# Token-sort and first-norm section of the pairs loop: the gather's waits on the sync engine and the order of work in the GpSimd step

A Trainium2 kernel in raw Bass, reviewed for correctness before it was run.

## The reference

~~~python
import numpy as np
import jax
import jax.numpy as jnp
def _softmax(x, axis=-1):
    return jax.nn.softmax(x, axis=axis)
def _gelu(x):
    return jax.nn.gelu(x, approximate=True)
def _silu(x):
    return jax.nn.silu(x)
def _sigmoid(x):
    return jax.nn.sigmoid(x)
def _layernorm(x, axis=-1, eps=1e-05):
    m = jnp.mean(x, axis=axis, keepdims=True)
    v = jnp.var(x, axis=axis, keepdims=True)
    return (x - m) / jnp.sqrt(v + eps)
def _scatter_add(tgt, idx, src, axis=0):
    return tgt.at[idx].add(src)
def _segment_sum(src, seg, n):
    return jax.ops.segment_sum(src, seg, n)
kernel_name = 'mk_audio_tower_d1_tok_audfeat256_r4_84e5c6'
def setup_inputs(seed: int=0):
    np.random.seed(seed)
    _w = jnp.asarray
    def _rec_inputs():
        import jax
        import jax.numpy as jnp
        _rk = jax.random.key(seed)
        x = -0.000113617 + 0.99993 * jax.random.normal(jax.random.fold_in(_rk, 1), (32, 256, 64), jnp.float32)
        return x
    x = _rec_inputs()
    def _L0_tok_setup():
        import jax, jax.numpy as jnp
        import numpy as np
        RATIO = 0.8
        key = jax.random.key(seed)
        k1, k2 = jax.random.split(key)
        B, N, D = (16, 5000, 64)
        x = jax.random.normal(k1, (B, N, D), dtype=jnp.float32)
        w = jax.random.normal(k2, (D,), dtype=jnp.float32) * (1.0 / np.sqrt(D))
        b = jnp.zeros((1,), dtype=jnp.float32)
        return {'x': x, 'w': w, 'b': b}
    _L0_tok_all = _L0_tok_setup()
    _L0_tok_in = {k: v for k, v in _L0_tok_all.items() if k in ('w', 'b')}
    del _L0_tok_all
    def _L0_attn_setup():
        import jax, jax.numpy as jnp
        import numpy as np
        import math
        B, S, D = (4, 1024, 64)
        key = jax.random.key(seed)
        ks = jax.random.split(key, 9)
        s = 1.0 / math.sqrt(D)
        return {'src': jax.random.normal(ks[0], (B, S, D), dtype=jnp.float32), 'Wq': jax.random.normal(ks[1], (D, D), dtype=jnp.float32) * s, 'bq': jax.random.normal(ks[2], (D,), dtype=jnp.float32) * s, 'Wk': jax.random.normal(ks[3], (D, D), dtype=jnp.float32) * s, 'bk': jax.random.normal(ks[4], (D,), dtype=jnp.float32) * s, 'Wv': jax.random.normal(ks[5], (D, D), dtype=jnp.float32) * s, 'bv': jax.random.normal(ks[6], (D,), dtype=jnp.float32) * s, 'Wo': jax.random.normal(ks[7], (D, D), dtype=jnp.float32) * s, 'bo': jax.random.normal(ks[8], (D,), dtype=jnp.float32) * s}
    _L0_attn_all = _L0_attn_setup()
    _L0_attn_in = {k: v for k, v in _L0_attn_all.items() if k in ('Wq', 'bq', 'Wk', 'bk', 'Wv', 'bv', 'Wo', 'bo')}
    del _L0_attn_all
    def _L0_ffn_setup():
        import jax, jax.numpy as jnp
        import numpy as np
        E = 8
        K = 2
        D = 64
        H = 128
        DOUT = 64
        EPS = 1e-05
        key = jax.random.key(seed)
        ks = jax.random.split(key, 9)
        s = 0.02
        return {'x': jax.random.normal(ks[0], (4, 2048, D), jnp.float32), 'gamma': 1.0 + 0.05 * jax.random.normal(ks[1], (D,), jnp.float32), 'beta': 0.05 * jax.random.normal(ks[2], (D,), jnp.float32), 'Wr': 0.01 * jax.random.normal(ks[3], (D, E), jnp.float32), 'br': jnp.zeros((E,), jnp.float32), 'W1': s * jax.random.normal(ks[4], (E, D, H), jnp.float32), 'b1': s * jax.random.normal(ks[5], (E, H), jnp.float32), 'W2': s * jax.random.normal(ks[6], (E, H, DOUT), jnp.float32), 'b2': s * jax.random.normal(ks[7], (E, DOUT), jnp.float32)}
    _L0_ffn_all = _L0_ffn_setup()
    _L0_ffn_in = {k: v for k, v in _L0_ffn_all.items() if k in ('gamma', 'beta', 'Wr', 'br', 'W1', 'b1', 'W2', 'b2')}
    del _L0_ffn_all
    return {'x': x, 'L0_tok_w': _L0_tok_in['w'], 'L0_tok_b': _L0_tok_in['b'], 'L0_attn_Wq': _L0_attn_in['Wq'], 'L0_attn_bq': _L0_attn_in['bq'], 'L0_attn_Wk': _L0_attn_in['Wk'], 'L0_attn_bk': _L0_attn_in['bk'], 'L0_attn_Wv': _L0_attn_in['Wv'], 'L0_attn_bv': _L0_attn_in['bv'], 'L0_attn_Wo': _L0_attn_in['Wo'], 'L0_attn_bo': _L0_attn_in['bo'], 'L0_ffn_gamma': _L0_ffn_in['gamma'], 'L0_ffn_beta': _L0_ffn_in['beta'], 'L0_ffn_Wr': _L0_ffn_in['Wr'], 'L0_ffn_br': _L0_ffn_in['br'], 'L0_ffn_W1': _L0_ffn_in['W1'], 'L0_ffn_b1': _L0_ffn_in['b1'], 'L0_ffn_W2': _L0_ffn_in['W2'], 'L0_ffn_b2': _L0_ffn_in['b2']}
def reference(x, L0_tok_w, L0_tok_b, L0_attn_Wq, L0_attn_bq, L0_attn_Wk, L0_attn_bk, L0_attn_Wv, L0_attn_bv, L0_attn_Wo, L0_attn_bo, L0_ffn_gamma, L0_ffn_beta, L0_ffn_Wr, L0_ffn_br, L0_ffn_W1, L0_ffn_b1, L0_ffn_W2, L0_ffn_b2):
    import jax
    import jax.numpy as jnp
    def _L0_tok_ref(x, w, b):
        import jax, jax.numpy as jnp
        import numpy as np
        RATIO = 0.8
        B, N, D = x.shape
        scores = jnp.einsum('bnd,d->bn', x, w) + b[0]
        k = max(1, int(N * RATIO))
        top_scores, top_indices = jax.lax.top_k(scores, k)
        gate = jax.nn.sigmoid(top_scores)[..., None]
        selected = jnp.take_along_axis(x, top_indices[..., None], axis=1)
        return selected * gate
    def _L0_attn_ref(src, Wq, bq, Wk, bk, Wv, bv, Wo, bo):
        import jax, jax.numpy as jnp
        import numpy as np
        import math
        B, S, D = (4, 1024, 64)
        q = src @ Wq.T + bq
        k = src @ Wk.T + bk
        v = src @ Wv.T + bv
        row_mask = (q[:, :, 0] != 0) & (k[:, :, 0] != 0)
        mask = row_mask[:, :, None]
        scale = 1.0 / math.sqrt(D)
        scores = jnp.einsum('bid,bjd->bij', q, k) * scale
        scores = jnp.where(mask, scores, jnp.float32(-1000000000.0))
        prob = jax.nn.softmax(scores, axis=-1)
        prob = jnp.where(mask, prob, 0.0)
        out = jnp.einsum('bij,bjd->bid', prob, v)
        return out @ Wo.T + bo
    def _L0_ffn_ref(x, gamma, beta, Wr, br, W1, b1, W2, b2):
        import jax, jax.numpy as jnp
        import numpy as np
        E = 8
        K = 2
        D = 64
        H = 128
        DOUT = 64
        EPS = 1e-05
        mu = jnp.mean(x, axis=-1, keepdims=True)
        var = jnp.mean(jnp.square(x - mu), axis=-1, keepdims=True)
        xn = (x - mu) * jax.lax.rsqrt(var + EPS) * gamma + beta
        logits = jnp.einsum('bsd,de->bse', xn, Wr) + br
        top_vals, top_idx = jax.lax.top_k(logits, K)
        w = jax.nn.softmax(top_vals, axis=-1)
        w_full = jnp.einsum('bsk,bske->bse', w, jax.nn.one_hot(top_idx, E, dtype=w.dtype))
        y = jnp.zeros(x.shape[:-1] + (DOUT,), x.dtype)
        for e in range(E):
            h = jax.nn.gelu(jnp.einsum('bsd,dh->bsh', xn, W1[e]) + b1[e], approximate=False)
            y_e = jnp.einsum('bsh,hd->bsd', h, W2[e]) + b2[e]
            y = y + y_e * w_full[..., e, None]
        return y
    h = _L0_tok_ref(x, L0_tok_w, L0_tok_b)
    h = h + _L0_attn_ref(_layernorm(h, axis=-1), L0_attn_Wq, L0_attn_bq, L0_attn_Wk, L0_attn_bk, L0_attn_Wv, L0_attn_bv, L0_attn_Wo, L0_attn_bo)
    h = h + _L0_ffn_ref(_layernorm(h, axis=-1), L0_ffn_gamma, L0_ffn_beta, L0_ffn_Wr, L0_ffn_br, L0_ffn_W1, L0_ffn_b1, L0_ffn_W2, L0_ffn_b2)
    return h
_drawn_inputs = setup_inputs
def setup_inputs(seed=0):
    import zlib
    import numpy as np
    out = dict(_drawn_inputs(seed))
    spreads = {'L0_ffn_br': (0.0, 0.1)}
    factors = {'L0_attn_bk': 8.0,
     'L0_ffn_gamma': 8.0,
     'L0_ffn_beta': 8.0,
     'L0_ffn_Wr': 3.774,
     'L0_ffn_W1': 2.903,
     'L0_ffn_b1': 8.0,
     'L0_ffn_W2': 2.864,
     'L0_ffn_b2': 2.745}
    for name, (base, spread) in spreads.items():
        noise = np.random.default_rng([zlib.crc32(name.encode()), seed]).standard_normal(out[name].shape)
        drawn = base * np.exp(spread * noise) if base else spread * noise
        out[name] = jnp.asarray(drawn.astype(out[name].dtype))
    for name, factor in factors.items():
        out[name] = (out[name] * factor).astype(out[name].dtype)
    return out
~~~

## The kernel before

This version passed the check below.

Parts that the change does not touch are left out, as marked.

~~~python
import concourse.bass as bass
from concourse import mybir
from concourse.alu_op_type import AluOpType as ALU
from contextlib import ExitStack
def audio_tower_kernel(
    nc: bass.Bass,
    x: bass.AP,
    tok_w: bass.AP,
    tok_b: bass.AP,
    Wq: bass.AP,
    bq: bass.AP,
    Wk: bass.AP,
    bk: bass.AP,
    Wv: bass.AP,
    bv: bass.AP,
    Wo: bass.AP,
    bo: bass.AP,
    gamma: bass.AP,
    beta: bass.AP,
    Wr: bass.AP,
    br: bass.AP,
    W1: bass.AP,
# ... lines 23 to 26 left out
):
# ... lines 28 to 31 left out
    ACT = mybir.ActivationFunctionType
    AX = mybir.AxisListType
    B, N, D = x.shape
    S = out.shape[1]
    P = 128
    T = N // P
    R = 2
    Q = S // R
    NE, HID = W1.shape[0], W1.shape[2]
    PAIRS = B // 2
    UNITS = PAIRS // 2
    TT = 2 * T
    G = 2 * R
    TU = 2 * G
    C = 2 * S
    VX = D + 2
    SCALE = float(D) ** -0.5
    EPS = 1e-5
    x_tiles = x.rearrange("b (t p) d -> p (b t) d", p=P)
    h_sorted = nc.dram_tensor("h_sorted", (B * N, D), fp32).ap()
    h_rows = h_sorted.rearrange("(b n) d -> b n d", b=B)[:, 0:S, :].rearrange("b (p r) d -> p b (r d)", r=R)
    out_rows = out.rearrange("b (p r) d -> p b (r d)", r=R)
    ctx = ExitStack()
    with ctx:
        def sb(name, shape, dt=fp32):
            return ctx.enter_context(nc.sbuf_tensor(name, shape, dt))
        def sem(name):
            return ctx.enter_context(nc.semaphore(name))
# ... lines 60 to 98 left out
        X = sb("X", [P, B * T, D])
        H1 = sb("H1", [Q, PAIRS, G * D])
        xw = sb("xw", [P, TT * D])
        ssum = sb("ssum", [P, TT])
        score = [sb(f"score{i}", [P, TT]) for i in range(2)]
        expneg = sb("expneg", [P, TT])
        gate1 = sb("gate1", [P, TT])
        gate = sb("gate", [P, TT])
        h = [sb(f"h{i}", [P, TT, D]) for i in range(2)]
        greater = sb("greater", [P, 2, (T + 1) * P], bf16)
        rowsum = sb("rowsum", [P, TT])
        ahead = sb("ahead", [P, TT])
        row_of = [sb(f"row_of{i}", [P, TT], i32) for i in range(2)]
        H0 = [sb(f"H0_{i}", [Q, G, D]) for i in range(2)]
        hsum = sb("hsum", [Q, G])
# ... lines 114 to 118 left out
        z = sb("z", [Q, G, D])
        zsplit = [sb(f"zsplit{i}", [Q, G, 2, D], fp32r) for i in range(2)]
        zT = [sb(f"zT{i}", [P, C], fp32r) for i in range(2)]
        qk = [sb(f"qk{i}", [P, C]) for i in range(2)]
# ... lines 123 to 126 left out
        E = [sb(f"E{i}", [Q, G, S]) for i in range(2)]
        den = [sb(f"den{i}", [Q, G]) for i in range(2)]
        ET = [sb(f"ET{i}", [Q, R * S]) for i in range(2)]
        OT = sb("OT", [P, S])
# ... lines 131 to 168 left out
        acc = [sb(f"acc{i}", [P, C]) for i in range(2)]
        y = sb("y", [Q, PAIRS, G, D])
        PS = [ctx.enter_context(nc.psum_tensor(f"PS{i}", [P, 512], fp32)) for i in range(8)]
        srow = PS[0]
        zT_ps = PS[1][:, 0:C]
        qk_ps = PS[2][:, 0:C]
        v_ps, csum_ps = PS[3][0:Q, 0:G * VX], PS[3][:, G * VX:G * VX + TT]
        S_ps = [PS[4], PS[5]]
        ET_ps = [PS[6], PS[7]]
# ... lines 178 to 185 left out
        N_CST, N_ATTN, N_FFN, N_W1 = 3, 12, 9, 2
        pool_prep, pool_cst, pe_prep, act_prep, dve_prep = (
            sem("pool_prep"), sem("pool_cst"), sem("pe_prep"), sem("act_prep"), sem("dve_prep"))
        PRE = 6
        pre = sem("pre")
        expneg_ok, srow_ok, csum_ok = sem("expneg_ok"), sem("srow_ok"), sem("csum_ok")
        CMP, RANK = TT, 2
        cmp_ok, ranked = sem("cmp_ok"), sem("ranked")
        scattered = [sem(f"scattered{i}") for i in range(2)]
        h0_in = [sem(f"h0_in{i}") for i in range(2)]
        NRM = 4
        nrm = sem("nrm")
        hb_ok, sq_ok, rstd_ok, z_ok, zhi_ok, zlo_ok = (
            sem("hb_ok"), sem("sq_ok"), sem("rstd_ok"), sem("z_ok"), sem("zhi_ok"), sem("zlo_ok"))
        zTp_ok, zT_ok = sem("zTp_ok"), sem("zT_ok")
        qkv_ok, qk_ok, k0_ok, v_ok = sem("qkv_ok"), sem("qk_ok"), sem("k0_ok"), sem("v_ok")
        S_ok, max_ok, exp_ok = sem("S_ok"), sem("max_ok"), sem("exp_ok")
        MAX, SCL, FIN = 3, 3, 2
# ... lines 204 to 207 left out
        LN = 5
        ln, usq_ok, urstd_ok, uhi_ok, ulo_ok = (
            sem("ln"), sem("usq_ok"), sem("urstd_ok"), sem("uhi_ok"), sem("ulo_ok"))
        uTp_ok, uT_ok = sem("uTp_ok"), sem("uT_ok")
        lgp_ok = sem("lgp_ok")
        TOP = 23
        top, tanh_ok = sem("top"), sem("tanh_ok")
        mTp_ok, mT_ok = sem("mTp_ok"), sem("mT_ok")
        mbp_ok, mb_ok = sem("mbp_ok"), sem("mb_ok")
        hidp_ok, hid_ok, yp_ok, ye_ok, acc_ok = (
            sem("hidp_ok"), sem("hid_ok"), sem("yp_ok"), sem("ye_ok"), sem("acc_ok"))
        backB_ok, y_ok = sem("backB_ok"), sem("y_ok")
        stored = sem("stored")
        block = ctx.enter_context(nc.Block())
        def item(half, j, lag, count):
            m = half + (j - lag) // 2
            n = 2 * half + (j - lag)
            if isinstance(half, int) and not 0 <= n < count:
                return None
            return n, m, (j - lag) % 2
        A_LAG, B_LAG = 8, 3
        def run_a(eng, step):
            for s in range(A_LAG):
                step(s // 2, s % 2)
            with eng.Fori(A_LAG // 2, PAIRS // 2) as half:
                step(half, 0)
                step(half, 1)
            for s in range(PAIRS, PAIRS + A_LAG):
                step(s // 2, s % 2)
        def run_b(eng, step):
            for s in range(B_LAG + 1):
                step(s // 2, s % 2)
            with eng.Fori((B_LAG + 1) // 2, UNITS // 2) as half:
                step(half, 0)
                step(half, 1)
            for s in range(UNITS, UNITS + B_LAG):
                step(s // 2, s % 2)
        def first(n, k=1):
            return isinstance(n, int) and n < k
        @block.sync
        def _(sp):
            cuts = [0, 1, 2, 4, PAIRS]
            sp.dma_start(X[:, 0:TT, :], x_tiles[:, 0:TT, :]).then_inc(x_in[0], 16)
            sp.dma_start(w_bc[:, :], tok_w.partition_broadcast(P)).then_inc(cst_in, 16)
            sp.dma_start(b_col[:, :], tok_b.partition_broadcast(P)).then_inc(cst_in, 16)
            sp.dma_start(bo_bc[:, :], bo.partition_broadcast(P)).then_inc(cst_in, 16)
            for i in (1, 2):
                a, b = TT * cuts[i], TT * cuts[i + 1]
                sp.dma_start(X[:, a:b, :], x_tiles[:, a:b, :]).then_inc(x_in[i], 16)
            for i in range(2):
                sp.dma_start(wqk_nat[:, i, :], Wq).then_inc(attn_in, 16)
                sp.dma_start(wqk_nat[:, 2 + i, :], Wk).then_inc(attn_in, 16)
                sp.dma_start(wv_nat[:, i, :], Wv).then_inc(attn_in, 16)
            sp.dma_start(wo_nat[:, :], Wo).then_inc(attn_in, 16)
            sp.dma_start(bqk_col[0:D, :], bq.unsqueeze(1)).then_inc(attn_in, 16)
            sp.dma_start(bqk_col[D:P, :], bk.unsqueeze(1)).then_inc(attn_in, 16)
            sp.dma_start(bv_col[:, :], bv.unsqueeze(1)).then_inc(attn_in, 16)
            sp.dma_start(vbias[:, D:D + 1], bq[0:1].partition_broadcast(Q)).then_inc(attn_in, 16)
            sp.dma_start(vbias[:, D + 1:VX], bk[0:1].partition_broadcast(Q)).then_inc(attn_in, 16)
            a, b = TT * cuts[3], TT * cuts[4]
            sp.dma_start(X[:, a:b, :], x_tiles[:, a:b, :]).then_inc(x_in[3], 16)
            for i in range(2):
                rows = slice(i * D, (i + 1) * D)
                sp.dma_start(gamma_col[rows, :], gamma.unsqueeze(1)).then_inc(ffn_in, 16)
                sp.dma_start(wr_raw[rows, :], Wr).then_inc(ffn_in, 16)
                sp.dma_start(b2_nat[:, i * D:(i + 1) * D], b2).then_inc(ffn_in, 16)
                sp.dma_start(w1_raw[rows, :, :], W1.rearrange("e d h -> d e h")).then_inc(w1_in, 16)
            sp.dma_start(br_bc[:, :], br.partition_broadcast(Q)).then_inc(ffn_in, 16)
            sp.dma_start(beta_col[:, :], beta.unsqueeze(1)).then_inc(ffn_in, 16)
            sp.dma_start(b1_nat[:, :], b1).then_inc(ffn_in, 16)
            sp.dma_start(w2_sb[:, :, :], W2.rearrange("e h d -> h e d")).then_inc(w1_in, 16)
            def step_a(half, j):
                it = item(half, j, 2, PAIRS)
                if it:
                    n, m, i = it
                    if not first(n, 2):
                        sp.wait_ge(nrm, NRM * (n - 2) + 2)
                        sp.wait_ge(hb_ok, n - 1)
                    sp.wait_ge(scattered[i], 16 * TT * (m + 1))
                    sp.dma_start(H0[i][:, :, :].rearrange("p (b r) d -> p b (r d)", b=2),
                                 h_rows[:, bass.ds(2 * n, 2), :]).then_inc(h0_in[i], 16)
            run_a(sp, step_a)
            def step_b(half, j):
                it = item(half, j, 3, UNITS)
                if it:
                    n, m, i = it
                    sp.wait_ge(y_ok, n + 1)
                    sp.dma_start(out_rows[:, bass.ds(4 * n, 4), :],
                                 y[:, bass.ds(2 * n, 2), :, :].rearrange("p c (b r) d -> p (c b) (r d)", r=R))\
                        .then_inc(stored, 16)
            run_b(sp, step_b)
            sp.wait_ge(stored, 16 * UNITS)
        @block.gpsimd
        def _(pool):
            pool.memset(ident[:, :], 0.0).then_inc(pool_prep, 1)
            pool.memset(later[:, :], 1.0).then_inc(pool_prep, 1)
            pool.memset(ones_bf[:, :], 1.0).then_inc(pool_prep, 1)
            pool.memset(neg_half[:, :], -0.5).then_inc(pool_prep, 1)
            pool.wait_ge(pool_prep, 4)
            pool.affine_select(out=ident[:, :], in_=ident[:, :], compare_op=ALU.not_equal, fill=1.0,
                               base=0, pattern=[[-1, P]], channel_multiplier=1).then_inc(pool_prep, 1)
            pool.affine_select(out=later[:, :], in_=later[:, :], compare_op=ALU.is_gt, fill=0.0,
                               base=0, pattern=[[1, T * P]], channel_multiplier=-1).then_inc(pool_prep, 1)
            pool.iota(row_index[:, :], pattern=[[N, B], [P, T]], base=0, channel_multiplier=1,
                      allow_small_or_imprecise_dtypes=True).then_inc(pool_prep, 1)
            pool.iota(falling[:, :], pattern=[[-1, NE]], base=NE, channel_multiplier=0,
                      allow_small_or_imprecise_dtypes=True).then_inc(pool_prep, 1)
            for i in range(2):
                pool.memset(k0[i][:, :], 0.0).then_inc(pool_prep, 1)
                pool.memset(mT[i][:, :].bitcast(fp32), 0.0).then_inc(pool_prep, 1)
            pool.memset(pick[:, :, :, :], 0.0).then_inc(pool_prep, 1)
            pool.wait_ge(pool_prep, POOL_PREP - 2)
            for part in range(2):
                pool.affine_select(out=pick[:, :, :, :], in_=pick[:, :, :, :], compare_op=ALU.not_equal,
                                   fill=1.0, base=-2 * NE * part, pattern=[[-1, NE], [-NE, 2], [0, D]],
                                   channel_multiplier=1).then_inc(pool_prep, 1)
                pool.wait_ge(pool_prep, POOL_PREP - 1 + part)
            pool.wait_ge(cst_in, 16 * N_CST)
            def step_a(half, j):
                it = item(half, j, 4, PAIRS)
                if it:
                    n, m, i = it
                    pool.wait_ge(zhi_ok, n + 1)
                    pool.tensor_tensor(zsplit[i][:, :, 1, :], z[:, :, :], zsplit[i][:, :, 0, :], ALU.subtract)\
                        .then_inc(zlo_ok, 1)
                it = item(half, j, 3, PAIRS)
                if it:
                    n, m, i = it
                    pool.wait_ge(h0_in[i], 16 * (m + 1))
                    pool.wait_ge(pool_prep, POOL_PREP)
                    pool.tensor_tensor(H1[:, bass.ds(n, 1), :].rearrange("p a (g d) -> p (a g) d", d=D),
                                       H0[i][:, :, :], bo_bc[0:Q, None, :].to_broadcast([Q, G, D]), ALU.add)\
                        .then_inc(hb_ok, 1)
                it = item(half, j, 1, PAIRS)
                if it:
                    n, m, i = it
                    pool.wait_ge(pre, PRE * (n + 1))
                    pool.wait_ge(ranked, RANK * (n + 1))
                    pool.wait_ge(pool_prep, POOL_PREP)
                    for t in range(TT):
                        pool.indirect_dma_start(
                            out=h_sorted[:, :],
                            out_offset=bass.IndirectOffsetOnAxis(ap=row_of[i][:, t:t + 1], axis=0),
                            in_=h[i][:, t, :], in_offset=None).then_inc(scattered[i], 16)
                it = item(half, j, 3, PAIRS)
                if it:
                    n, m, i = it
                    if not first(n):
                        pool.wait_ge(z_ok, n)
                    pool.wait_ge(nrm, NRM * (n + 1))
                    pool.tensor_tensor(rstd[:, :], hvar_eps[:, :], neg_half[:, 0:G], ALU.pow).then_inc(rstd_ok, 1)
            run_a(pool, step_a)
            def step_b(half, j):
                nxt, main = item(half, j, 0, UNITS), item(half, j, 2, UNITS)
                for e in range(1, NE):
                    if main:
                        n, m, i = main
                        pool.wait_ge(ye_ok, NE * n + e + 1)
                        if e > 1:
                            pool.wait_ge(acc_ok, (NE - 1) * n + e - 1)
                        pool.tensor_tensor(acc[i][:, :], acc[i][:, :], ye[e % 2][:, :], ALU.add)\
                            .then_inc(acc_ok, 1)
                    if nxt and e == 1:
                        n, m, i = nxt
                        pool.wait_ge(ln, LN * n + 4)
                        pool.tensor_tensor(urstd[:, :], uvar_eps[:, :], neg_half[:, :], ALU.pow)\
                            .then_inc(urstd_ok, 1)
                    if nxt and e == 5:
                        n, m, i = nxt
                        pool.wait_ge(uhi_ok, n + 1)
                        pool.tensor_tensor(usplit[:, :, 1, :], uz[:, :, :], usplit[:, :, 0, :], ALU.subtract)\
                            .then_inc(ulo_ok, 1)
            run_b(pool, step_b)
        @block.scalar
        def _(act):
            act.wait_ge(pe_prep, 1)
            act.activation(wqk_hi[:, :], PS[0][:, 0:2 * D], ACT.Copy).then_inc(act_prep, 1)
            act.activation(woT[:, :], PS[1][0:D, 0:D], ACT.Copy).then_inc(act_prep, 1)
            act.wait_ge(pe_prep, 2)
            act.activation(wvx_hi[:, 0:D], PS[2][:, 0:D], ACT.Copy).then_inc(act_prep, 1)
            act.activation(wvx_hi[:, D:VX], PS[0][:, 0:D + 1:D], ACT.Copy).then_inc(act_prep, 1)
            act.activation(vbias[:, 0:D], PS[2][0:Q, D:2 * D], ACT.Copy).then_inc(act_prep, 1)
            act.wait_ge(dve_prep, 5)
            act.activation(w1_hi[:, :, :], w1_g[:, :, :], ACT.Copy).then_inc(act_prep, 1)
            act.wait_ge(pool_prep, POOL_PREP)
            act.activation(wr_split[:, 0, :], wr_g[:, :], ACT.Copy).then_inc(act_prep, 1)
            act.activation(spread[:, :, :], pick[:, :, :, :].rearrange("p e c d -> p e (c d)"), ACT.Copy)\
                .then_inc(act_prep, 1)
            def step_a(half, j):
                it = item(half, j, 5, PAIRS)
                if it:
                    n, m, i = it
                    act.wait_ge(zTp_ok, n + 1)
                    if not first(n, 2):
                        act.wait_ge(qkv_ok, n - 1)
                    act.activation(zT[i][:, :], zT_ps, ACT.Copy).then_inc(zT_ok, 1)
                it = item(half, j, 4, PAIRS)
                if it:
                    n, m, i = it
                    act.wait_ge(z_ok, n + 1)
                    if not first(n, 2):
                        act.wait_ge(zTp_ok, n - 1)
                        act.wait_ge(zlo_ok, n - 1)
                    act.activation(zsplit[i][:, :, 0, :], z[:, :, :], ACT.Copy).then_inc(zhi_ok, 1)
                it = item(half, j, 3, PAIRS)
                if it:
                    n, m, i = it
                    act.wait_ge(nrm, NRM * n + 2)
                    act.activation(sq[:, :, :], hc[:, :, :], ACT.Square, scale=D ** -0.5).then_inc(sq_ok, 1)
                it = item(half, j, 7, PAIRS)
                if it:
                    n, m, i = it
                    for b in range(2):
                        act.wait_ge(ETp_ok, 2 * n + b + 1)
                        if not first(n):
                            act.wait_ge(OTp_ok, n)
                        act.activation(ET[b][:, :], ET_ps[b][0:Q, 0:R * S], ACT.Copy).then_inc(ET_ok, 1)
                it = item(half, j, 0, PAIRS)
                if it:
                    n, m, i = it
                    act.wait_ge(pre, PRE * n + 3)
                    act.activation(expneg[:, :], score[i][:, :], ACT.Exp, scale=-1.0).then_inc(expneg_ok, 1)
                it = item(half, j, 6, PAIRS)
                if it:
                    n, m, i = it
                    act.wait_ge(max_ok, MAX * (n + 1))
                    if not first(n, 2):
# ... lines 435 to 440 left out
                    last.then_inc(exp_ok, 1)
                it = item(half, j, 5, PAIRS)
                if it:
                    n, m, i = it
# ... lines 445 to 448 left out
                    act.activation(qk[i][:, :], qk_ps, ACT.Identity, bias=bqk_col[:, 0:1]).then_inc(qk_ok, 1)
                it = item(half, j, 7, PAIRS)
                if it:
                    n, m, i = it
# ... lines 453 to 464 left out
            def step_b(half, j):
                nxt, prep, main, prev = (item(half, j, lag, UNITS) for lag in range(4))
                for e in range(NE):
                    if main and e >= 1:
# ... lines 469 to 505 left out
        def _(pe):
            pe.wait_ge(pool_prep, 5)
            pe.wait_ge(attn_in, 16 * N_ATTN)
            pe.transpose(PS[0][:, 0:D], wqk_nat[:, 0:2, :].rearrange("o c d -> o (c d)"), ident[0:D, 0:D])
# ... lines 510 to 525 left out
            def step_a(half, j):
                it = item(half, j, 6, PAIRS)
                if it:
                    n, m, i = it
# ... lines 530 to 533 left out
                    for b in range(2):
# ... lines 535 to 538 left out
                        last.then_inc(S_ok, 1)
                beats, project = item(half, j, 1, PAIRS), item(half, j, 5, PAIRS)
                if beats:
                    n, m, i = beats
                    pe.wait_ge(cmp_ok, CMP * (n + 1))
                    v_before = item(half, j, 6, PAIRS)
                    if v_before:
                        pe.wait_ge(v_ok, v_before[0] + 1)
# ... lines 547 to 554 left out
                if project:
                    n, m, i = project
                    pe.wait_ge(zlo_ok, n + 1)
                    if not first(n):
                        pe.wait_ge(zT_ok, n)
                    for g in range(G):
                        last = pe.transpose(zT_ps[:, g * Q:(g + 1) * Q],
                                            zsplit[i][:, g, :, :].rearrange("p c d -> p (c d)").bitcast(fp32),
                                            ident[0:Q, 0:Q])
                    last.then_inc(zTp_ok, 1)
                it = item(half, j, 7, PAIRS)
                if it:
                    n, m, i = it
# ... lines 568 to 578 left out
                if project:
# ... lines 580 to 584 left out
                    if beats:
                        pe.wait_ge(ranked, RANK * beats[0] + 1)
                    pe.matmul(qk_ps, wqk_hi[:, :], zT[i][:, :], start=True, stop=False)
                    pe.matmul(qk_ps, wqk_lo[:, :], zT[i][:, :], start=False, stop=True)
# ... lines 589 to 592 left out
                    last.then_inc(qkv_ok, 1)
                it = item(half, j, 7, PAIRS)
                if it:
                    n, m, i = it
# ... lines 597 to 602 left out
                    last.then_inc(OTp_ok, 1)
                it = item(half, j, 0, PAIRS)
                if it:
                    n, m, i = it
                    pe.wait_ge(pre, PRE * n + 3)
                    if not first(n):
                        pe.wait_ge(cmp_ok, CMP * n)
                    for t in range(TT):
                        last = pe.transpose(srow[:, t * P:(t + 1) * P],
                                            score[i][:, t:t + 1].to_broadcast([P, P]), ident[:, :])
                    last.then_inc(srow_ok, 1)
                it = item(half, j, 7, PAIRS)
                if it:
                    n, m, i = it
# ... lines 617 to 621 left out
            run_a(pe, step_a)
            pe.wait_ge(h1_ok, FIN * PAIRS)
            pe.wait_ge(act_prep, ACT_PREP)
            pe.wait_ge(dve_prep, DVE_PREP)
            def step_b(half, j):
                prep, main, prev = (item(half, j, lag, UNITS) for lag in range(1, 4))
                for e in range(NE):
                    late, f = (main, e - 1) if e else (prev, NE - 1)
# ... lines 630 to 708 left out
        def _(dve):
            dve.wait_ge(act_prep, 5)
            dve.tensor_tensor(wqk_lo[:, :], PS[0][:, 0:2 * D], wqk_hi[:, :], ALU.subtract).then_inc(dve_prep, 1)
            dve.tensor_tensor(wvx_lo[:, 0:D], PS[2][:, 0:D], wvx_hi[:, 0:D], ALU.subtract).then_inc(dve_prep, 1)
            dve.tensor_tensor(wvx_lo[:, D:VX], PS[0][:, 0:D + 1:D], wvx_hi[:, D:VX], ALU.subtract)\
                .then_inc(dve_prep, 1)
            dve.wait_ge(ffn_in, 16 * N_FFN)
            dve.wait_ge(w1_in, 16 * (N_W1 + 1))
            dve.tensor_scalar(w1_g[:, :, :], w1_raw[:, :, :], gamma_col[:, 0:1], None, ALU.mult)\
                .then_inc(dve_prep, 1)
            dve.tensor_scalar(wr_g[:, :], wr_raw[:, :], gamma_col[:, 0:1], None, ALU.mult).then_inc(dve_prep, 1)
            dve.wait_ge(pe_prep, 3)
            dve.tensor_copy(b1_T[:, :], PS[3][:, NE:2 * NE]).then_inc(dve_prep, 1)
# ... lines 722 to 725 left out
            dve.wait_ge(act_prep, ACT_PREP)
            dve.tensor_tensor(w1_lo[:, :, :], w1_g[:, :, :], w1_hi[:, :, :], ALU.subtract).then_inc(dve_prep, 1)
            dve.tensor_tensor(wr_split[:, 1, :], wr_g[:, :], wr_split[:, 0, :], ALU.subtract).then_inc(dve_prep, 1)
            dve.wait_ge(cst_in, 16 * N_CST)
            def score_products(n, m, i):
                if isinstance(n, int) and n < 3:
                    dve.wait_ge(x_in[n], 16)
                elif isinstance(n, int) and n == 3:
                    dve.wait_ge(x_in[3], 16)
                dve.tensor_tensor(xw[:, :].rearrange("p (t d) -> p t d", d=D), X[:, bass.ds(TT * n, TT), :],
                                  w_bc[:, None, :].to_broadcast([P, TT, D]), ALU.mult).then_inc(pre, 1)
            def score_sum(n, m, i):
                dve.wait_ge(pre, PRE * n + 1)
                dve.tensor_reduce(ssum[:, :], xw[:, :].rearrange("p (t d) -> p t d", d=D), AX.X, ALU.add)\
                    .then_inc(pre, 1)
            def score_bias(n, m, i):
                dve.wait_ge(pre, PRE * n + 2)
                dve.tensor_scalar(score[i][:, :], ssum[:, :], b_col[:, 0:1], None, ALU.add).then_inc(pre, 1)
            def gate_one_plus(n, m, i):
                dve.wait_ge(expneg_ok, n + 1)
                dve.tensor_scalar(gate1[:, :], expneg[:, :], 1.0, None, ALU.add).then_inc(pre, 1)
            def gate_value(n, m, i):
                dve.wait_ge(pre, PRE * n + 4)
                dve.reciprocal(gate[:, :], gate1[:, :]).then_inc(pre, 1)
            def gated(n, m, i):
                dve.wait_ge(pre, PRE * n + 5)
                if not first(n, 2):
                    dve.wait_ge(scattered[i], 16 * TT * m)
                dve.tensor_tensor(h[i][:, :, :], X[:, bass.ds(TT * n, TT), :],
                                  gate[:, :, None].to_broadcast([P, TT, D]), ALU.mult).then_inc(pre, 1)
            def compare(n, m, i):
                dve.wait_ge(srow_ok, n + 1)
                if not first(n):
                    dve.wait_ge(csum_ok, n)
                    dve.wait_ge(ranked, RANK * n)
                for b in range(2):
                    for t in range(T):
# ... lines 763 to 768 left out
            def rank_less_index(n, m, i):
                dve.wait_ge(csum_ok, n + 1)
                dve.wait_ge(cmp_ok, CMP * (n + 1))
                dve.tensor_tensor(ahead[:, :], rowsum[:, :], csum_ps, ALU.subtract).then_inc(ranked, 1)
            def rank_row(n, m, i):
                dve.wait_ge(ranked, RANK * n + 1)
                if not first(n, 2):
                    dve.wait_ge(scattered[i], 16 * TT * m)
                dve.tensor_tensor(row_of[i][:, :], ahead[:, :], row_index[:, bass.ds(TT * n, TT)], ALU.add)\
                    .then_inc(ranked, 1)
            def norm_sum(n, m, i):
                dve.wait_ge(h0_in[i], 16 * (m + 1))
                dve.tensor_reduce(hsum[:, :], H0[i][:, :, :], AX.X, ALU.add).then_inc(nrm, 1)
            def norm_center(n, m, i):
                dve.wait_ge(nrm, NRM * n + 1)
                dve.scalar_tensor_tensor(out=hc[:, :, :], in0=hsum[:, :, None].to_broadcast([Q, G, D]),
                                         scalar=1.0 / D, in1=H0[i][:, :, :], op0=ALU.mult, op1=ALU.subtract)\
                    .then_inc(nrm, 1)
            def norm_var(n, m, i):
                dve.wait_ge(sq_ok, n + 1)
                dve.tensor_reduce(hvar[:, :], sq[:, :, :], AX.X, ALU.add).then_inc(nrm, 1)
            def norm_var_eps(n, m, i):
                dve.wait_ge(nrm, NRM * n + 3)
                dve.tensor_scalar(hvar_eps[:, :], hvar[:, :], EPS, None, ALU.add).then_inc(nrm, 1)
            def norm_z(n, m, i):
                dve.wait_ge(rstd_ok, n + 1)
                if not first(n):
                    dve.wait_ge(zlo_ok, n)
                dve.scalar_tensor_tensor(out=z[:, :, :], in0=hc[:, :, :], scalar=-1.0,
                                         in1=rstd[:, :, None].to_broadcast([Q, G, D]), op0=ALU.mult, op1=ALU.mult)\
                    .then_inc(z_ok, 1)
            def values(n, m, i):
# ... lines 801 to 803 left out
                dve.tensor_tensor(v[i][:, :, :], v_ps.rearrange("p (g c) -> p g c", g=G),
                                  vbias[:, None, :].to_broadcast([Q, G, VX]), ALU.add).then_inc(v_ok, 1)
            def keys(n, m, i):
                dve.wait_ge(qk_ok, n + 1)
# ... lines 808 to 819 left out
            def minus_max(n, m, i):
                dve.wait_ge(max_ok, MAX * n + 2)
                if not first(n, 2):
                    dve.wait_ge(exp_ok, n - 1)
                dve.tensor_scalar(nmax[i][:, :], smax[:, :], -SCALE, None, ALU.mult).then_inc(max_ok, 1)
            def one_over_den(n, m, i):
                dve.wait_ge(exp_ok, n + 1)
# ... lines 827 to 836 left out
            def attention(n, m, i):
                dve.wait_ge(scaled, SCL * (n + 1))
                dve.wait_ge(back_ok, n + 1)
                for b in range(2):
                    last = dve.tensor_tensor(
                        attn[:, b, :, :], back_ps.rearrange("p (r b d) -> p b r d", r=R, b=2)[:, b, :, :],
                        rden_qk[i][:, R * b:R * (b + 1), None].to_broadcast([Q, R, D]), ALU.mult)
                last.then_inc(h1_ok, 1)
            def residual(n, m, i):
                dve.wait_ge(hb_ok, n + 1)
                dve.wait_ge(h1_ok, FIN * n + 1)
                H1n = H1[:, bass.ds(n, 1), :].rearrange("p a f -> p (a f)")
                dve.tensor_tensor(H1n, attn[:, :, :, :].rearrange("p b r d -> p (b r d)"), H1n, ALU.add)\
                    .then_inc(h1_ok, 1)
            def step_a(half, j):
                for stage, lag in (
# ... lines 853 to 856 left out
                        (norm_var, 3), (gate_value, 0), (norm_var_eps, 3), (gated, 0), (keys, 5), (values, 5)):
                    it = item(half, j, lag, PAIRS)
                    if it:
                        stage(*it)
            dve.wait_ge(pool_prep, POOL_PREP)
            run_a(dve, step_a)
            def norm(it, part):
                n, m, i = it
                rows = H1[:, bass.ds(2 * n, 2), :].rearrange("p c (g d) -> p (c g) d", d=D)
                if part == 0:
                    dve.tensor_reduce(usum[:, :], rows, AX.X, ALU.add).then_inc(ln, 1)
                    dve.wait_ge(ln, LN * n + 1)
                    dve.scalar_tensor_tensor(out=uc[:, :, :], in0=usum[:, :, None].to_broadcast([Q, TU, D]),
                                             scalar=1.0 / D, in1=rows, op0=ALU.mult, op1=ALU.subtract)\
                        .then_inc(ln, 1)
                if part == 1:
                    dve.wait_ge(usq_ok, n + 1)
                    dve.tensor_reduce(uvar[:, :], usq[:, :, :], AX.X, ALU.add).then_inc(ln, 1)
                    dve.wait_ge(ln, LN * n + 3)
                    dve.tensor_scalar(uvar_eps[:, :], uvar[:, :], EPS * EPS, None, ALU.add).then_inc(ln, 1)
                if part == 2:
                    dve.wait_ge(urstd_ok, n + 1)
                    if not first(n):
                        dve.wait_ge(ulo_ok, n)
                    dve.scalar_tensor_tensor(out=uz[:, :, :], in0=uc[:, :, :], scalar=-1.0,
                                             in1=urstd[:, :, None].to_broadcast([Q, TU, D]),
                                             op0=ALU.mult, op1=ALU.mult).then_inc(ln, 1)
            def largest(done, src, top_, is_, pr_, pm_):
                dve.tensor_reduce(top_[:, :], src[:, :, :], AX.X, ALU.max).then_inc(top, 1)
                dve.wait_ge(top, done + 1)
                dve.tensor_tensor(is_[:, :, :], src[:, :, :], top_[:, :, None].to_broadcast([Q, TU, NE]),
                                  ALU.is_equal).then_inc(top, 1)
                dve.wait_ge(top, done + 2)
                dve.tensor_tensor(pr_[:, :, :], is_[:, :, :], falling[:, None, :].to_broadcast([Q, TU, NE]),
                                  ALU.mult).then_inc(top, 1)
                dve.wait_ge(top, done + 3)
                dve.tensor_reduce(pm_[:, :], pr_[:, :, :], AX.X, ALU.max).then_inc(top, 1)
            def route(it, part):
                n, m, i = it
                def bc(a):
                    return a[:, :, None].to_broadcast([Q, TU, NE])
                def flat(a):
                    return a[:, :, :].rearrange("p g e -> p (g e)")
                if part < 2:
# ... lines 901 to 903 left out
                    dve.tensor_tensor(lg_hi[:, tiles, :], parts[:, :, 0, :],
                                      br_eff[:, None, :].to_broadcast([Q, G, NE]), ALU.add).then_inc(top, 1)
                    dve.wait_ge(top, TOP * n + 2 * part + 1)
                    dve.tensor_tensor(lg[:, tiles, :], parts[:, :, 1, :], lg_hi[:, tiles, :], ALU.add)\
# ... lines 908 to 911 left out
                if part == 3:
# ... lines 913 to 918 left out
                    largest(TOP * n + 10, lg2, top2, is2, pr2, pm2)
                    dve.tensor_tensor(gap[:, :], top1[:, :], top2[:, :], ALU.subtract).then_inc(top, 1)
                if part == 4:
                    dve.wait_ge(top, TOP * n + 15)
                    dve.tensor_tensor(sel2[:, :, :], pr2[:, :, :], bc(pm2), ALU.is_equal).then_inc(top, 1)
                if part == 5:
# ... lines 925 to 939 left out
                    for c in range(2):
                        last = dve.tensor_tensor(msplit[:, :, 1, c, :], mix[:, G * c:G * (c + 1), :],
                                                 msplit[:, :, 0, c, :], ALU.subtract)
                    last.then_inc(top, 1)
            def step_b(half, j):
                nxt, prep, main, fin = (item(half, j, lag, UNITS) for lag in range(4))
                for e in range(NE):
                    if main:
# ... lines 948 to 983 left out
POOL_PREP = 8 + 4 + 1 + 2
ACT_PREP = 8
DVE_PREP_PSUM = 9
DVE_PREP = 11
_INS = ['x', 'L0_tok_w', 'L0_tok_b', 'L0_attn_Wq', 'L0_attn_bq', 'L0_attn_Wk', 'L0_attn_bk', 'L0_attn_Wv',
        'L0_attn_bv', 'L0_attn_Wo', 'L0_attn_bo', 'L0_ffn_gamma', 'L0_ffn_beta', 'L0_ffn_Wr', 'L0_ffn_br',
        'L0_ffn_W1', 'L0_ffn_b1', 'L0_ffn_W2', 'L0_ffn_b2']
KEPT = 0.8
def kernel(**inputs):
# ... lines 993 to 998 left out
    for name in _INS:
        a = _np.ascontiguousarray(inputs[name])
        arrays[f"in_{name}"] = a
        args.append(nc.dram_tensor(f"in_{name}", a.shape, _mybir.dt.from_np(a.dtype), kind="ExternalInput").ap())
    b, n, d = inputs['x'].shape
    args.append(nc.dram_tensor("out_0", (b, max(1, int(n * KEPT)), d), _mybir.dt.float32, kind="ExternalOutput").ap())
# ... lines 1005 to 1008 left out
~~~

## The change

The gather that loads sorted rows into `H0` should carry one wait instead of three. The GpSimd step is reordered so that the residual-bias add and the `rstd` power for pair n-2 come before the scatter of pair n. The scatter's completion count then stands for the release of the `H0` slot as well as for the arrival of the rows. It also takes the short `rstd` operation out from behind four indirect DMAs.

~~~diff
--- before.py
+++ after.py
@@ -279,11 +279,8 @@
             def step_a(half, j):
                 it = item(half, j, 2, PAIRS)
                 if it:
                     n, m, i = it
-                    if not first(n, 2):
-                        sp.wait_ge(nrm, NRM * (n - 2) + 2)
-                        sp.wait_ge(hb_ok, n - 1)
                     sp.wait_ge(scattered[i], 16 * TT * (m + 1))
                     sp.dma_start(H0[i][:, :, :].rearrange("p (b r) d -> p b (r d)", b=2),
                                  h_rows[:, bass.ds(2 * n, 2), :]).then_inc(h0_in[i], 16)
             run_a(sp, step_a)
@@ -323,40 +320,40 @@
                                    channel_multiplier=1).then_inc(pool_prep, 1)
                 pool.wait_ge(pool_prep, POOL_PREP - 1 + part)
             pool.wait_ge(cst_in, 16 * N_CST)
             def step_a(half, j):
-                it = item(half, j, 4, PAIRS)
-                if it:
-                    n, m, i = it
-                    pool.wait_ge(zhi_ok, n + 1)
-                    pool.tensor_tensor(zsplit[i][:, :, 1, :], z[:, :, :], zsplit[i][:, :, 0, :], ALU.subtract)\
-                        .then_inc(zlo_ok, 1)
+                send = item(half, j, 1, PAIRS)
                 it = item(half, j, 3, PAIRS)
                 if it:
                     n, m, i = it
                     pool.wait_ge(h0_in[i], 16 * (m + 1))
                     pool.wait_ge(pool_prep, POOL_PREP)
                     pool.tensor_tensor(H1[:, bass.ds(n, 1), :].rearrange("p a (g d) -> p (a g) d", d=D),
                                        H0[i][:, :, :], bo_bc[0:Q, None, :].to_broadcast([Q, G, D]), ALU.add)\
                         .then_inc(hb_ok, 1)
-                it = item(half, j, 1, PAIRS)
-                if it:
-                    n, m, i = it
-                    pool.wait_ge(pre, PRE * (n + 1))
-                    pool.wait_ge(ranked, RANK * (n + 1))
-                    pool.wait_ge(pool_prep, POOL_PREP)
+                it = item(half, j, 4, PAIRS)
+                if it:
+                    n, m, i = it
+                    pool.wait_ge(zhi_ok, n + 1)
+                    pool.tensor_tensor(zsplit[i][:, :, 1, :], z[:, :, :], zsplit[i][:, :, 0, :], ALU.subtract)\
+                        .then_inc(zlo_ok, 1)
+                if send:
+                    pool.wait_ge(pre, PRE * (send[0] + 1))
+                    pool.wait_ge(ranked, RANK * (send[0] + 1))
+                it = item(half, j, 3, PAIRS)
+                if it:
+                    n, m, i = it
+                    if not first(n):
+                        pool.wait_ge(z_ok, n)
+                    pool.wait_ge(nrm, NRM * (n + 1))
+                    pool.tensor_tensor(rstd[:, :], hvar_eps[:, :], neg_half[:, 0:G], ALU.pow).then_inc(rstd_ok, 1)
+                if send:
+                    n, m, i = send
                     for t in range(TT):
                         pool.indirect_dma_start(
                             out=h_sorted[:, :],
                             out_offset=bass.IndirectOffsetOnAxis(ap=row_of[i][:, t:t + 1], axis=0),
                             in_=h[i][:, t, :], in_offset=None).then_inc(scattered[i], 16)
-                it = item(half, j, 3, PAIRS)
-                if it:
-                    n, m, i = it
-                    if not first(n):
-                        pool.wait_ge(z_ok, n)
-                    pool.wait_ge(nrm, NRM * (n + 1))
-                    pool.tensor_tensor(rstd[:, :], hvar_eps[:, :], neg_half[:, 0:G], ALU.pow).then_inc(rstd_ok, 1)
             run_a(pool, step_a)
             def step_b(half, j):
                 nxt, main = item(half, j, 0, UNITS), item(half, j, 2, UNITS)
                 for e in range(1, NE):
~~~

## The check

The check is the build for the chip, then a run in the instruction-level simulator with its race detector on. The run must end, and the outputs must be finite and agree with the reference within bounds. The ways it can end:

A. it passes
B. a data race: two accesses to the same memory (SBUF, PSUM or DRAM) that nothing orders, a PSUM bank conflict among them
C. a semaphore race: a wait that different increments can meet, or an increment or clear that is not ordered with a wait and can change what the wait sees
D. deadlock or hang: instructions wait on each other for ever, whether the build finds the cycle, the simulator stops, or the run times out
E. NaN or inf turns up in an output or on the way
F. wrong values: finite, but they differ from the reference by more than the check allows
G. a read of memory that was never written or still holds another tile's data, or an access out of bounds
H. the build refuses the kernel: no space, an operand or instruction that the hardware rules do not allow, or a check of the builder such as low-precision accumulation
I. the chip stops the program with an error

## The review, before the run

Sizes: B=32, N=256, S=204, Q=102, T=2, TT=4, PAIRS=16. `H0` has two slots, so the load of pair n overwrites the slot of pair n-2.

**`H0[i]`, the slot whose release changed.** The writer is the SP load of pair n. The readers of pair n-2 are DVE `norm_sum` and `norm_center`, and the Pool add into `H1`. The old release waits were `nrm >= NRM*(n-2)+2` and `hb_ok >= n-1`. Now only `sp.wait_ge(scattered[i], 16 * TT * (m + 1))` remains.

- DVE readers. Pool step s=n+1 runs `rstd` for pair n-2 after `pool.wait_ge(nrm, NRM * (n + 1))` with that pair's index, so `nrm >= 4(n-1)`. The scatter of pair n follows that wait. For n=2, Pool waits nrm>=4 in step 3, issues scatter 2, and SP then waits scattered[0]>=128. The old demand was nrm>=2. A real wait carries this edge, so it is closed.
- Pool reader. The add for pair n-2 is issued in the same Pool step, ahead of the scatter. Its own increment is on `hb_ok`. From there to the scatter, Pool waits on `zhi_ok`, `pre`, `ranked`, `z_ok` and `nrm`.
  - `zhi_ok >= n-2` concerns pair n-3.
  - `z_ok >= n-2` concerns `norm_z` of pair n-3.
  - `pre` and `ranked` concern pair n.
  - `nrm` comes from DVE, which reads `H0` independently of the add.
  - None of these follows from the add finishing. `hb_ok` itself is next waited on in DVE `residual`, much later.

So the edge from the add's read of `H0[i]` to SP's overwrite is only Pool program order from a compute instruction to a DMA issue. Issue order is not completion. The Trainium skill's GPSIMD Engine Reference says that an instruction's completion gates only what waits on its semaphore, and that the Q7 cores do not hold each other back. The add covers partitions 0 to 101, so seven cores share it, while descriptor generation uses a pair of cores.

The kernel treats same-engine completion the same way elsewhere. `norm_center` waits on `nrm` from `norm_sum` on the same engine, and `compare` waits on `ranked`, which DVE itself raises. A detector that requires those waits should also see the add and the next load as unordered. In time the add (256 elements per partition) would finish well before four indirect DMAs and a load, so values should be right. The fault would be one of ordering only.

**Deadlock.** Scatter n now also waits for `norm_var_eps` of pair n-2 in DVE step n+1. That needs load n-2 and scatter n-2, both earlier. Consumers of scatter n (`gated` and `rank_row` of pair n+2, SP load n) come later. The add now precedes zlo, so zlo of pair s-4 also waits for `h0_in` of pair s-3, which does not depend on it. No cycle.

**Semaphores.** On `scattered[i]`, pair n+2's scatters follow `gated` of n+2, which waits for pair n's full count, so increments cannot mix. On `h0_in[i]`, load n+2 follows scatter n+2, issued after Pool passed its `h0_in` wait for pair n and after the `nrm` wait that proves DVE passed its own. `hb_ok`, `zlo_ok` and `rstd_ok` keep one increment per pair.

**Other buffers.** `rstd` is still guarded by `z_ok`. `hvar_eps` is read after `nrm` and rewritten after `norm_z` saw `rstd_ok`. `zsplit` keeps its `zhi_ok` and `zlo_ok` waits. `h` and `row_of` are read by the scatter after `pre` and `ranked`, which are still waited on before it. The dropped `pool_prep` wait in the send is covered by the one at the end of preparation.

**Loop edges.** `send` exists for s=1 to 16 and the lag-3 items for s=3 to 18. Every load with n>=2 therefore has its add and `rstd` in the step that issues its scatter. Shapes, dtypes, PSUM use and numerics are unchanged.

The place that deserves the least trust is the missing completion edge from the `H1` add on Pool to the next load into the same `H0` slot. The main doubt is whether the detector counts Pool program order into a DMA as ordering.

A 0.32, B 0.60, C 0.02, D 0.03, E 0.005, F 0.01, G 0.01, H 0.003, I 0.002

Forecast: B

## The result

The version failed with a data race.

~~~text
RaceCondition: Single-core race (core 0)
WRITE(H0_0) without proper synchronization with prior op READ(H0_0) which is Pool instruction #29, but this WRITE is only synchronized with Pool instructions through #20. The current op is SDMA packets on HWDGE queue of SP (qSPDynamicHW) engines 0,1,2,3,4,5 (#32 on engine 0).
Prior Instruction I-244 :  PL TensorTensor wait:S[pool_prep]>=15 out=[dt.float32@H1_set:[[4096, 102], [1, 256]]] in=[dt.float32@H0_0_set:[[256, 102], [1, 256]], dt.float32@bo_bc_set:[[64, 102], [0, 4], [1, 64]]] op=AluOpType.add  update:S[hb_ok]++1
Current Instruction I-88 :  SP DMACopy wait:S[scattered0]>=128 out=[dt.float32@H0_0_set:[[256, 102], [128, 2], [1, 128]]] in=[dt.float32@h_sorted_set+65536:[[128, 102], [16384, 2], [1, 128]]] queue=qSPDynamicHW mode=Copy oob_is_err=True cce_op=AluOpType.bypass single_packet=False ant_dge_precooked=True  update:S[h0_in0]+=16
~~~

## The repair

A later version passed the same check. Against the failing version:

~~~diff
--- before.py
+++ after.py
@@ -333,18 +333,20 @@
                 it = item(half, j, 4, PAIRS)
                 if it:
                     n, m, i = it
                     pool.wait_ge(zhi_ok, n + 1)
                     pool.tensor_tensor(zsplit[i][:, :, 1, :], z[:, :, :], zsplit[i][:, :, 0, :], ALU.subtract)\
                         .then_inc(zlo_ok, 1)
                 if send:
                     pool.wait_ge(pre, PRE * (send[0] + 1))
                     pool.wait_ge(ranked, RANK * (send[0] + 1))
+                    if not first(send[0], 2):
+                        pool.wait_ge(hb_ok, send[0] - 1)
                 it = item(half, j, 3, PAIRS)
                 if it:
                     n, m, i = it
                     if not first(n):
                         pool.wait_ge(z_ok, n)
                     pool.wait_ge(nrm, NRM * (n + 1))
                     pool.tensor_tensor(rstd[:, :], hvar_eps[:, :], neg_half[:, 0:G], ALU.pow).then_inc(rstd_ok, 1)
                 if send:
                     n, m, i = send
~~~

## Why

**The lines.** The change deletes `sp.wait_ge(hb_ok, n - 1)` from the SP step. That wait told the load of pair n that Pool's add for pair n-2 had finished reading the same `H0` slot. What remains is `sp.wait_ge(scattered[i], 16 * TT * (m + 1))`. The new order in the Pool step issues the add before the scatter, but it waits nowhere for the add to complete.

**The trip in the message.** The write waits for `S[scattered0]>=128`. With TT = 4 that is 64·(m+1), so m = 1, i = 0 and n = 2. Its source offset 65536 is 2·n·N·D = 4·256·64, which agrees. The read is the add with no offset into `H1`, so it is pair 0. Both touch `H0_0`.

**Order of events on Pool.** Step s = 3 has half = 1 and j = 1. Lag 3 gives pair 0 and lag 1 gives pair 2.
1. The add for pair 0 is issued. It reads `H0_0` and raises `hb_ok` when it completes.
2. There is no lag-4 item yet. Pool waits for `pre >= 18` and `ranked >= 6`, which are DVE's work on pair 2.
3. `first(0)` skips the `z_ok` wait. Pool waits for `nrm >= 4`, which is DVE's work on pair 0, and issues the `rstd` power.
4. The four indirect DMAs of pair 2 are issued. Their completion takes `scattered[0]` from 64 to 128.
5. SP wakes and overwrites `H0_0`.

None of these waits depends on step 1 having completed. DVE's `nrm` work reads `H0_0` too, but does not depend on the add. So the only link from the add to the load is that Pool issued the add earlier. The checker does not accept that: the add is Pool instruction #29, and the write is "only synchronized with Pool instructions through #20".

**The other deleted wait was not a fault.** `sp.wait_ge(nrm, NRM * (n - 2) + 2)` protected DVE's `norm_sum` and `norm_center`. Pool now waits for `nrm >= NRM*(n-1)`, the larger value, before it issues scatter n. That wait reaches SP through `scattered`. The repair does not put the SP wait back, and the run passed.

**The repair.** Its two lines are one guarded wait: `if not first(send[0], 2):` and `pool.wait_ge(hb_ok, send[0] - 1)`. For n = 2 the value is 1, the completion of the add for pair 0. In general `hb_ok >= n-1` means that the adds of pairs 0 to n-2 are done. The scatter is issued after that, and SP waits for the scatter, so the add's read now precedes the load. The guard skips pairs 0 and 1, whose slots have no earlier reader. The wait cannot block for ever on its own step: the add it needs stands earlier in that step.

This is a cure. It restores the deleted edge with the same semaphore and value, carried by Pool instead of SP. The rest of the reorder is left as it was, and the swap of the add with the `zlo` subtraction plays no part in the fault.

**Not settled.** The failing run stopped at the race, so whether its values would have been right was not run. How the checker numbers Pool instructions, and so what #20 is, is not shown.

## On a chip

Possibly: the Trainium skill's "GPSIMD Engine Reference" says that consecutive Pool instructions do not hold the eight cores back for each other, so a lagging core could read rows of pair n into `H1` of pair n-2 and spoil the residual. At that page's two-input rate the add takes roughly half a microsecond, and it has the `rstd` power, four indirect DMAs and the load's start behind it, so a visible error is unlikely. No chip run is shown.

## The review in hindsight

The review was right and gave the cause in full. The step that decided it was going through the waits between the add and the scatter one at a time, saying which pair or engine each concerns, and concluding "None of these follows from the add finishing." It also separated the DVE readers, which a real `nrm` wait still covers, from the Pool reader. The repair confirms that split by restoring only the `hb_ok` edge.

Its remaining doubt, "whether the detector counts Pool program order into a DMA as ordering", is what held A at 0.32. The message answers it: Pool order into the scatter's issue did not count as completion of the add. The review could have leaned harder on the old code. There SP waited on `hb_ok` even though Pool also issued the add before the scatter in the same step.

## What to carry to other kernels

When several waits are folded into one semaphore, list every reader of the reused buffer and find, for each, a wait on its completion or an explicit drain of its engine that lies upstream of that semaphore. Pool having issued a compute reader, such as the add here, before the DMA that raises the semaphore is not such a wait. One reader may be covered through another engine's wait, as the DVE readers were here, while its neighbour is not.
